# Out-weight multiply of the attention output moved from the Vector engine to GpSimd, interleaved with the row scatter

A Trainium2 kernel in raw Bass, reviewed for correctness before it was run.

## The reference

~~~python
import numpy as np
import jax
import jax.numpy as jnp
def _softmax(x, axis=-1):
    return jax.nn.softmax(x, axis=axis)
def _gelu(x):
    return jax.nn.gelu(x, approximate=True)
def _silu(x):
    return jax.nn.silu(x)
def _sigmoid(x):
    return jax.nn.sigmoid(x)
def _layernorm(x, axis=-1, eps=1e-05):
    m = jnp.mean(x, axis=axis, keepdims=True)
    v = jnp.var(x, axis=axis, keepdims=True)
    return (x - m) / jnp.sqrt(v + eps)
def _scatter_add(tgt, idx, src, axis=0):
    return tgt.at[idx].add(src)
def _segment_sum(src, seg, n):
    return jax.ops.segment_sum(src, seg, n)
kernel_name = 'mk_xattn_ffn_d1_seqx_r4_112bde'
def setup_inputs(seed: int=0):
    np.random.seed(seed)
    _w = jnp.asarray
    def _rec_inputs():
        import jax
        import jax.numpy as jnp
        _rk = jax.random.key(seed)
        x = -0.0005207 + 1.001 * jax.random.normal(jax.random.fold_in(_rk, 1), (32, 128, 256), jnp.float32)
        _lenS = 128 - jax.random.randint(jax.random.fold_in(_rk, 7), (32,), 0, max(1, 128 // 4) + 1, jnp.int32)
        _lenS2 = 128 - jax.random.randint(jax.random.fold_in(_rk, 8), (32,), 0, max(1, 128 // 4) + 1, jnp.int32)
        _ctx_1024P = jax.random.normal(jax.random.fold_in(_rk, 11), (32, 16, 256), jnp.float32)
        _ctx_1024c = jax.random.dirichlet(jax.random.fold_in(_rk, 511), 0.3 * jnp.ones((16,), jnp.float32), (32, 128))
        _ctx_1024t = jnp.einsum('bsk,bkd->bsd', _ctx_1024c, _ctx_1024P)
        _ctx_1024t = _ctx_1024t * jax.lax.rsqrt(jnp.mean(jnp.square(_ctx_1024t)) + 1e-12) * 0.953939
        ctx_1024 = -0.000514642 + 1.00011 * (_ctx_1024t + 0.3 * jax.random.normal(jax.random.fold_in(_rk, 611), (32, 128, 256), jnp.float32))
        return (x, ctx_1024)
    x, ctx_1024 = _rec_inputs()
    def _L0_xattn_setup():
        import jax, jax.numpy as jnp
        import numpy as np
        B, S, E, NH = (1, 512, 256, 8)
        DH = E // NH
        EPS = 1e-06
        LN_EPS = 1e-05
        key = jax.random.key(seed)
        ks = jax.random.split(key, 8)
        q = jax.random.normal(ks[0], (B, S, E), dtype=jnp.float32)
        k = jax.random.normal(ks[1], (B, S, E), dtype=jnp.float32)
        v = jax.random.normal(ks[2], (B, S, E), dtype=jnp.float32)
        scale = 1.0 / np.sqrt(3 * E)
        igate_w = jax.random.normal(ks[3], (NH, 3 * E), dtype=jnp.float32) * scale
        igate_b = jax.random.normal(ks[4], (NH,), dtype=jnp.float32) * 0.1
        fgate_w = jax.random.normal(ks[5], (NH, 3 * E), dtype=jnp.float32) * scale
        fgate_b = jnp.linspace(3.0, 6.0, NH, dtype=jnp.float32)
        out_w = 1.0 + 0.1 * jax.random.normal(ks[6], (E,), dtype=jnp.float32)
        return {'q': q, 'k': k, 'v': v, 'igate_w': igate_w, 'igate_b': igate_b, 'fgate_w': fgate_w, 'fgate_b': fgate_b, 'out_w': out_w}
    _L0_xattn_all = _L0_xattn_setup()
    _L0_xattn_in = {k: v for k, v in _L0_xattn_all.items() if k in ('igate_w', 'igate_b', 'fgate_w', 'fgate_b', 'out_w')}
    del _L0_xattn_all
    def _L0_ffn_setup():
        import jax, jax.numpy as jnp
        import numpy as np
        TOP_K = 2
        key = jax.random.key(seed)
        ks = jax.random.split(key, 6)
        B, S, D, F, E = (2, 512, 256, 1024, 8)
        sd = 1.0 / np.sqrt(D)
        sf = 1.0 / np.sqrt(F)
        return {'x': jax.random.normal(ks[0], (B, S, D), jnp.float32), 'gate_w': jax.random.normal(ks[1], (D, E), jnp.float32) * sd, 'w1': jax.random.normal(ks[2], (E, D, F), jnp.float32) * sd, 'b1': jax.random.normal(ks[3], (E, F), jnp.float32) * 0.01, 'w2': jax.random.normal(ks[4], (E, F, D), jnp.float32) * sf, 'b2': jax.random.normal(ks[5], (E, D), jnp.float32) * 0.01}
    _L0_ffn_all = _L0_ffn_setup()
    _L0_ffn_in = {k: v for k, v in _L0_ffn_all.items() if k in ('gate_w', 'w1', 'b1', 'w2', 'b2')}
    del _L0_ffn_all
    return {'x': x, 'ctx_1024': ctx_1024, 'L0_xattn_igate_w': _L0_xattn_in['igate_w'], 'L0_xattn_igate_b': _L0_xattn_in['igate_b'], 'L0_xattn_fgate_w': _L0_xattn_in['fgate_w'], 'L0_xattn_fgate_b': _L0_xattn_in['fgate_b'], 'L0_xattn_out_w': _L0_xattn_in['out_w'], 'L0_ffn_gate_w': _L0_ffn_in['gate_w'], 'L0_ffn_w1': _L0_ffn_in['w1'], 'L0_ffn_b1': _L0_ffn_in['b1'], 'L0_ffn_w2': _L0_ffn_in['w2'], 'L0_ffn_b2': _L0_ffn_in['b2']}
def reference(x, ctx_1024, L0_xattn_igate_w, L0_xattn_igate_b, L0_xattn_fgate_w, L0_xattn_fgate_b, L0_xattn_out_w, L0_ffn_gate_w, L0_ffn_w1, L0_ffn_b1, L0_ffn_w2, L0_ffn_b2):
    import jax
    import jax.numpy as jnp
    def _L0_xattn_ref(q, k, v, igate_w, igate_b, fgate_w, fgate_b, out_w):
        import jax, jax.numpy as jnp
        import numpy as np
        B, S, E, NH = (1, 512, 256, 8)
        DH = E // NH
        EPS = 1e-06
        LN_EPS = 1e-05
        Bq, Sq, Eq = q.shape
        nh = igate_b.shape[0]
        dh = Eq // nh
        gi = jnp.concatenate([q, k, v], axis=-1)
        ig = (gi @ igate_w.T + igate_b).transpose(0, 2, 1)
        fg = (gi @ fgate_w.T + fgate_b).transpose(0, 2, 1)
        qh = q.reshape(Bq, Sq, nh, dh).transpose(0, 2, 1, 3)
        kh = k.reshape(Bq, Sq, nh, dh).transpose(0, 2, 1, 3)
        vh = v.reshape(Bq, Sq, nh, dh).transpose(0, 2, 1, 3)
        log_f = jax.nn.log_sigmoid(fg)
        cs = jnp.cumsum(log_f, axis=-1)
        diff = cs[..., :, None] - cs[..., None, :]
        mask = jnp.tril(jnp.ones((Sq, Sq), dtype=bool))
        log_fg_mat = jnp.where(mask, diff, -jnp.inf)
        log_D = log_fg_mat + ig[..., None, :]
        max_log_D = jnp.max(log_D, axis=-1, keepdims=True)
        D = jnp.exp(log_D - max_log_D)
        qk = jnp.einsum('bhsd,bhtd->bhst', qh, kh) / jnp.sqrt(jnp.float32(dh))
        C = qk * D
        normalizer = jnp.maximum(jnp.abs(C.sum(-1, keepdims=True)), jnp.exp(-max_log_D))
        h = jnp.einsum('bhst,bhtd->bhsd', C / (normalizer + EPS), vh)
        mean = h.mean(-1, keepdims=True)
        var = ((h - mean) ** 2).mean(-1, keepdims=True)
        hn = (h - mean) / jnp.sqrt(var + LN_EPS)
        hn = hn * out_w.reshape(nh, dh)[None, :, None, :]
        return hn.transpose(0, 2, 1, 3).reshape(Bq, Sq, Eq)
    def _L0_ffn_ref(x, gate_w, w1, b1, w2, b2):
        import jax, jax.numpy as jnp
        import numpy as np
        TOP_K = 2
        B, S, D = x.shape
        T = B * S
        xf = x.reshape(T, D)
        gate_scores = jax.nn.softmax(xf @ gate_w, axis=-1)
        topk_scores, topk_idx = jax.lax.top_k(gate_scores, TOP_K)
        topk_scores = topk_scores / jnp.sum(topk_scores, axis=-1, keepdims=True)
        h = jax.nn.gelu(jnp.einsum('td,edf->etf', xf, w1) + b1[:, None, :], approximate=False)
        y = jnp.einsum('etf,efd->etd', h, w2) + b2[:, None, :]
        tok = jnp.arange(T)
        y_sel = y[topk_idx.T, tok[None, :]]
        out = jnp.einsum('kt,ktd->td', topk_scores.T, y_sel)
        return out.reshape(B, S, D)
    x = x + _L0_xattn_ref(_layernorm(x, axis=-1), ctx_1024, ctx_1024, L0_xattn_igate_w, L0_xattn_igate_b, L0_xattn_fgate_w, L0_xattn_fgate_b, L0_xattn_out_w)
    x = x + _L0_ffn_ref(_layernorm(x, axis=-1), L0_ffn_gate_w, L0_ffn_w1, L0_ffn_b1, L0_ffn_w2, L0_ffn_b2)
    return x
_drawn_inputs = setup_inputs
def setup_inputs(seed=0):
    import zlib
    import numpy as np
    out = dict(_drawn_inputs(seed))
    spreads = {}
    factors = {'L0_xattn_igate_b': 64.0, 'L0_ffn_b1': 8.0, 'L0_ffn_b2': 8.0}
    for name, (base, spread) in spreads.items():
        noise = np.random.default_rng([zlib.crc32(name.encode()), seed]).standard_normal(out[name].shape)
        drawn = base * np.exp(spread * noise) if base else spread * noise
        out[name] = jnp.asarray(drawn.astype(out[name].dtype))
    for name, factor in factors.items():
        out[name] = (out[name] * factor).astype(out[name].dtype)
    return out
~~~

## The kernel before

This version passed the check below.

Parts that the change does not touch are left out, as marked.

~~~python
from contextlib import ExitStack
import concourse.bass as bass
from concourse import mybir
ALU = mybir.AluOpType
ACT = mybir.ActivationFunctionType
AX = mybir.AxisListType.X
F32 = mybir.dt.float32
F16 = mybir.dt.float16
BF16 = mybir.dt.bfloat16
I32 = mybir.dt.int32
P = 128
R = 2 * P
EPS = 1e-6
LN_EPS = 1e-5
BIG = 1e30
HUGE = 1e20
W_SCALE = 64.0
class Chain:
    def __init__(self, sem, per_step):
        self.sem, self.per_step, self.base, self.n = sem, per_step, 0, 0
    def begin(self, step, n=0):
        self.base, self.n = step * self.per_step, n
# ... lines 23 to 32 left out
def build(nc, x, ctx_in, igate_w, igate_b, fgate_w, fgate_b, out_w, gate_w, w1, b1, w2, b2, out):
    NB, S, D = x.shape
    NH = igate_b.shape[0]
    DH = D // NH
    HG = P // DH
    KC = D // P
    NE, _, F = w1.shape
    FC = F // P
    SB = 4
    NSTEP = NB // SB
    T = NB * S
    G = SB * NH
    QK_SCALE = float(DH) ** -0.5
    assert S == P and D == KC * P and NH == KC * HG and NSTEP % 2 == 0
    NT = (2 * T + NE * (R - 1)) // R
    NBIG = 2 * T // R
    NV = 2 * NE
    REGION = T + R
    PAD_ROW = NE * REGION
    TABLE = PAD_ROW + R
    ROW = D + P // 8
    F_TOK, F_REV, F_LESS, F_SECOND = D, D + 1, D + 2, D + 3
    LOOP_TURNS = (NBIG - 3) // 4
    EARLY = 13
    EARLY_STEPS = 5
    LATE = NT - EARLY
    LATE_BIG = NBIG - EARLY
    assert NT == NBIG + NE - 1 and R == 2 * P and NE % 2 == 0
    LOOP_FIRST = EARLY // 4
    assert EARLY_STEPS * SB * S * 2 // R - (NE - 1) >= EARLY and EARLY == 4 * LOOP_FIRST + 1
    HALVES = ((0, 0), (0, 1), (1, 0))
    DVE_NEXT, DVE_GATES, DVE_HERE, DVE_LAST, ACT_NEXT, ACT_HERE, ACT_LAST = 11, 2, 8, 8, 1, 1, 1
    DVE_CHOOSE, DVE_RECORDS = 9, 7
    DVE_SPLIT = 3
# ... lines 67 to 70 left out
    table = nc.dram_tensor("expert_rows", (TABLE, ROW), F32, kind="Internal").ap()
    w1_dram = w1.rearrange("e (k p) f -> (e k) p f", p=P)
    w2_dram = w2.rearrange("e (h c p) d -> (e h) p c d", h=2, p=P)
    NPIECE = NE * 4
    PW = 1024
    assert NPIECE == NB and F == PW and FC * D == 2 * PW
    with ExitStack() as ctx:
        def sb(name, shape, dt=F32):
            return ctx.enter_context(nc.sbuf_tensor(name, shape, dt))
        def sem(name):
            return ctx.enter_context(nc.semaphore(name))
# ... lines 82 to 90 left out
        E = sb("decay_slots", [P, SB, NH, P])
        Hs = sb("h_slots", [P, SB, NH, DH + 1])
        work = sb("work", [P, SB, D])
        stage = sb("weight_stage", [P, 2, PW])
        ident = sb("ident", [P, P])
# ... lines 96 to 106 left out
        parts = sb("three_parts", [3 * G, 2, 2, P], BF16)
        outw = sb("out_w_rows", [P, D])
        gbias = sb("gate_bias_rows", [P, 2, NH])
        wraw = E[0:2 * NH, 0, :, :].rearrange("p a c -> p (a c)")[:, 0:3 * D]
# ... lines 111 to 190 left out
        ps_s = ctx.enter_context(nc.psum_tensor("scores", [P, HG, 512], F32))
        ps_h = ctx.enter_context(nc.psum_tensor("pv", [P, 512], F32))
        ps_m = ctx.enter_context(nc.psum_tensor("gate_bank", [P, 512], F32))
        ps_x = ctx.enter_context(nc.psum_tensor("route_bank", [P, 512], F32))
        ps_t = ctx.enter_context(nc.psum_tensor("turn_bank", [P, 512], F32))
# ... lines 196 to 201 left out
        ps_tot = ps_x[:, 128:128 + NE]
        s_held = sem("held")
        s_const = sem("const_in")
        s_b2 = sem("b2_in")
# ... lines 206 to 241 left out
        s_xb = sem("xf_scale_ready")
        s_ho = sem("h_scaled")
        s_hw = sem("h_weighted")
        s_qn = sem("q_normed")
        s_vc = sem("v_ready")
# ... lines 247 to 288 left out
        SCATTERED = SB * 16
# ... lines 290 to 298 left out
        NEXT_LAST, LAST = divmod(NSTEP - 2, 2), divmod(NSTEP - 1, 2)
        SLOTS_FULL = [(EARLY_STEPS + 1 - n) // 2 for n in range(2)]
        SLOT = (R // P) * ROW
# ... lines 302 to 309 left out
        yo = [v_last[:, b * 2 * D:(b + 1) * 2 * D].rearrange("p (b d) -> p b d", d=D) for b in range(2)]
        yo += [work[:, 2 * b:2 * b + 2, :] for b in range(2)]
        low_homes = [xfn[:, :, :, :].rearrange("p a j w -> p (a j w)")[:, s * 1024:(s + 1) * 1024].bitcast(F16)
                     for s in range(2)]
# ... lines 314 to 316 left out
        NLOW = len(w1_low)
        ps_xt = ps_t
        ps_y = (ps_h, ps_m)
        FQ = FC // 4
# ... lines 321 to 353 left out
        with nc.Block() as block:
            @block.sync
            def _(sp):
                def consts():
                    sp.dma_start(gwr, gate_w.rearrange("(k p) e -> p k e", p=P)).then_inc(s_const, 16)
                    sp.dma_start(outw[:, :], out_w.partition_broadcast(P)).then_inc(s_const, 16)
                    for a, gate in ((0, igate_b), (1, fgate_b)):
                        sp.dma_start(graw[:, a, :], gate.partition_broadcast(P)).then_inc(s_const, 16)
                def weights(step, n):
                    g, half, q = number(step), n % 2, n // 2
                    if n >= 2 or some(step, 1):
                        sp.wait_ge(s_lo, g * 4 + (n - 1))
                        sp.sem_inc(s_held, 1)
                    dst = stage[:, half, :]
                    if half:
                        dst = dst.rearrange("p (c d) -> p c d", d=D)
                    sp.dma_start(dst, (w1_dram, w2_dram)[half][g * 2 + q]).then_inc(s_w[half], 16)
                def load_x(step):
                    g = number(step)
                    if some(step, 1):
                        sp.wait_ge(s_tq, g * SB)
                        sp.sem_inc(s_held, 1)
                    sp.dma_start(xin[:, :, :], xs_dram[g]).then_inc(s_x, 16)
                def load_ctx(step):
                    g = number(step)
                    if some(step, 1):
                        sp.wait_ge(s_tq, g * SB)
                        sp.sem_inc(s_held, 1)
                        sp.wait_ge(s_vm, g * 2)
                        sp.sem_inc(s_held, 1)
                    sp.dma_start(ctxb[:, :, :], ctx_dram[g]).then_inc(s_ctx, 16)
                def load_residual(step):
                    g = number(step)
                    if some(step, 1):
                        sp.wait_ge(s_xf, g * SB)
                        sp.sem_inc(s_held, 1)
                        sp.wait_ge(s_xo, g * 16)
                        sp.sem_inc(s_held, 1)
                    sp.dma_start(xres[:, :, :], xs_dram[g]).then_inc(s_xr, 16)
                def write_x1(step):
                    g = number(step)
                    sp.wait_ge(s_x1, g + 1)
                    sp.sem_inc(s_held, 1)
                    sp.dma_start(out_dram[g], xres[:, :, :]).then_inc(s_xo, 16)
                def body(last, step, nxt, after):
# ... lines 399 to 413 left out
                def clear(row):
                    sp.dma_start(table[row, :].rearrange("(b p) w -> p b w", p=P),
                                 zeros.unsqueeze(1).broadcast_to([P, R // P, ROW])).then_inc(s_clear, 16)
                def first_steps():
                    load_x(S0)
# ... lines 419 to 505 left out
            def _(pool):
                pool.sem_inc(s_af, FREE0)
                pool.memset(ident[:, :], 0.0).then_inc(s_c0, 1)
                pool.memset(tri[:, :], 1.0).then_inc(s_c0, 1)
# ... lines 510 to 517 left out
                                   base=0, pattern=[[1, P]], channel_multiplier=-1).then_inc(s_cp, 1)
                pool.affine_select(out=tri_s[:, :], in_=tri_s[:, :], compare_op=ALU.is_ge, fill=0.0,
                                   base=-1, pattern=[[1, P]], channel_multiplier=-1).then_inc(s_cp, 1)
                pool.memset(ones[:, :], 1.0).then_inc(s_cp, 1)
                pool.memset(low[:, :], -3e38).then_inc(s_cp, 1)
                pool.affine_select(out=never[:, :], in_=never[:, :], compare_op=ALU.is_ge, fill=-BIG,
                                   base=0, pattern=[[1, P]], channel_multiplier=-1).then_inc(s_cp, 1)
                for to, one in ((ident_h, 1.0), (minus_h, -1.0)):
                    pool.affine_select(out=to[:, :], in_=to[:, :], compare_op=ALU.not_equal, fill=one,
                                       base=0, pattern=[[-1, P]], channel_multiplier=1).then_inc(s_cp, 1)
                for n, (to, one) in enumerate(((pick, 1.0), (unpick, -1.0))):
                    for r in range(3):
                        if r:
                            pool.wait_ge(s_pick[n], r)
                        pool.affine_select(out=to[:, :], in_=to[:, :], compare_op=ALU.not_equal, fill=one,
                                           base=-G * r, pattern=[[-1, G]],
                                           channel_multiplier=1).then_inc(s_pick[n], 1)
                heads = centring[:, :].rearrange("p (k e) -> p k e", k=HG)
                pool.affine_select(out=heads, in_=heads, compare_op=ALU.is_ge, fill=0.0, base=0,
                                   pattern=[[-DH, HG], [0, DH]], channel_multiplier=1).then_inc(s_mean, 1)
                pool.wait_ge(s_mean, 1)
                pool.affine_select(out=heads, in_=heads, compare_op=ALU.is_ge, fill=0.0, base=DH - 1,
                                   pattern=[[DH, HG], [0, DH]], channel_multiplier=-1).then_inc(s_mean, 1)
                pool.wait_ge(s_mean, 2)
                pool.affine_select(out=centring[:, :], in_=centring[:, :], compare_op=ALU.not_equal,
                                   fill=1.0 - 1.0 / DH, base=0, pattern=[[-1, P]],
                                   channel_multiplier=1).then_inc(s_cp, 1)
                for p in range(2):
                    pool.memset(vaug[:, p, :, :, DH:DH + 1], 1.0).then_inc(s_cp, 1)
                pool.iota(it_rev[:, :, :], [[0, SB], [-1, NE]], base=NE, channel_multiplier=0).then_inc(s_cp, 1)
                pool.iota(it_base[:, :], [[REGION, NE]], base=0, channel_multiplier=0).then_inc(s_cp, 1)
                pool.iota(tile_i[:, :], [[1, LATE]], base=0, channel_multiplier=0).then_inc(s_cp, 1)
                pool.memset(split_i[:, 0:LATE_BIG - 1], 0.0).then_inc(s_cp, 1)
                pool.iota(split_i[:, LATE_BIG - 1:LATE], [[1, NE // 2], [0, 2]], base=0,
                          channel_multiplier=0).then_inc(s_cp, 1)
                pool.memset(second_i[:, 0:LATE_BIG + 1], 0.0).then_inc(s_cp, 1)
                pool.iota(second_i[:, LATE_BIG + 1:LATE], [[0, NE // 2 - 1], [-P, 2]], base=P,
                          channel_multiplier=0).then_inc(s_cp, 1)
                pool.iota(past_i[:, :], [[P, R // P]], base=1, channel_multiplier=1).then_inc(s_cp, 1)
                for p in range(2):
                    pool.memset(xfn[:, p, :, D:ROW], 0.0).then_inc(s_cp, 1)
                def scatter(step):
                    g = number(step)
                    if some(step, 2):
                        for done in s_sc[step[1]]:
                            pool.wait_ge(done, step[0] * SCATTERED)
                            pool.sem_inc(s_held, 1)
                    else:
                        pool.wait_ge(s_cp, 21)
                    pool.iota(xfn[:, step[1], :, F_TOK].bitcast(I32), [[S, SB]], base=g * SB * S,
                              channel_multiplier=1).then_inc(s_tok, 1)
                    pool.wait_ge(s_tok, g + 1)
                    pool.wait_ge(s_rec, g + 1)
                    pool.sem_inc(s_held, 1)
                    for j in range(SB):
                        for k in range(2):
                            if j:
                                pool.wait_ge(s_sc[step[1]][k], step[0] * SCATTERED + j * 16)
                                pool.sem_inc(s_held, 1)
                            pool.indirect_dma_start(
                                table, bass.IndirectOffsetOnAxis(ap=sloti[:, step[1], j, k:k + 1], axis=0),
                                xfn[:, step[1], j, :], None, bounds_check=TABLE - 1,
                                oob_is_err=False).then_inc(s_sc[step[1]][k], 16)
                def body(last, step, nxt, after):
                    if last is not None:
                        scatter(last)
                def first_steps():
                    scatter(S0)
                first_steps()
                run_steps(body, pool)
                def add_rows(tr):
                    k = tr.slot(-1)
                    for b in range(tr.rows(-1) // P):
                        pool.wait_ge(s_y, tr.t * 2 + (Y0 - 1 + b))
                        pool.sem_inc(s_held, 1)
                        pool.indirect_dma_start(out_rows, bass.IndirectOffsetOnAxis(ap=ids[:, k, b:b + 1], axis=0),
                                                yo[k][:, b, :], None, bounds_check=T - 1, oob_is_err=False,
                                                compute_op=ALU.add).then_inc(s_add, 16)
                    halves = max(tr.t - NBIG, 0) if isinstance(tr.t, int) else 0
                    pool.wait_ge(s_add, tr.t * (16 * 2) - 16 * halves)
                    pool.sem_inc(s_af, 1)
                def turn(tr, first, left):
                    add_rows(tr)
                pool.wait_ge(s_pv, (NSTEP - 1) * SB)
                pool.memset(zeros, 0.0).then_inc(s_zero, 1)
                pool.wait_ge(s_xo, 16 * EARLY_STEPS)
                for n in range(1, 3):
                    add_rows(Turn(0, n))
                scatter(NEXT_LAST)
                for n in range(3, 7):
                    add_rows(Turn(0, n))
                scatter(LAST)
                for n in range(7, EARLY):
                    add_rows(Turn(0, n))
                pool.wait_ge(s_xo, 16 * NSTEP)
                late_turns(pool, turn)
            @block.scalar
            def _(act):
                act.preload_act_table_set("natural_log_exp_and_others")
                for o, gate in ((0, igate_w), (NH, fgate_w)):
                    for r in range(HG):
                        act.dma_start(wraw[o + KC * r:o + KC * r + KC, :], gate[r::HG, :]).then_inc(s_const, 16)
                act.dma_start(b1raw, b1.rearrange("e (c p) -> (e c) p", p=P)).then_inc(s_const, 16)
                def rsqrt_guess(var, ln, y, chain, ready, done, count):
                    act.wait_ge(ready, count)
                    chain.link(act, act.activation(ln, var, ACT.Ln))
                    act.activation(y, ln, ACT.Exp, scale=-0.5).then_inc(done, 1)
                def next_guess(step):
                    c_an.begin(number(step))
# ... lines 627 to 691 left out
                def h_out(step, j):
# ... lines 693 to 697 left out
                    act.activation(Hs[:, j, :, :], h, ACT.Copy)
                    act.activation(work[:, j, :].rearrange("p (h e) -> p h e", h=NH), h[:, :, 0:DH],
                                   ACT.Square).then_inc(s_hev, 1)
                def h_guess(step):
# ... lines 702 to 1001 left out
            def _(pe):
# ... lines 1003 to 1029 left out
                def decay_args(step, j, r):
# ... lines 1031 to 1036 left out
                    pe.matmul(ps_t[:, :], parts[:, step[1], 0, :],
                              pick[:, first:first + HG].unsqueeze(2).broadcast_to([3 * G, HG, P]),
                              start=True, stop=False)
                    for u in range(HG):
                        pe.matmul(ps_t[:, u * P:(u + 1) * P],
                                  unpick[:, first + u:first + u + 1].broadcast_to([3 * G, P]),
                                  parts[:, step[1], 1, :], start=False, stop=False)
                    pe.matmul(ps_t[:, :], ident_h[:, :], never[:, :].unsqueeze(1).broadcast_to([P, HG, P]),
                              start=False, stop=True).then_inc(s_ar, 1)
                def gates(step):
# ... lines 1047 to 1068 left out
                def turn_max(step):
                    g = number(step)
                    pe.wait_ge(s_run, g + 1)
                    pe.sem_inc(s_held, 1)
                    pe.transpose(ps_ab, runs[2 * G:, 1, :], ident[2 * G:3 * G, 2 * G:3 * G]).then_inc(s_ab, 1)
                def scores(step, j):
# ... lines 1075 to 1087 left out
                def stream(n):
                    for _ in range(n):
                        pe.matmul(ps_h[:, :], ident_h[:, :], never[:, :].unsqueeze(1).broadcast_to([P, SB, P]),
                                  start=True, stop=True)
                def stream_between(step, n):
# ... lines 1093 to 1123 left out
                def times_v(step, j):
# ... lines 1125 to 1127 left out
                    for u in range(KC):
                        for k in range(HG):
                            h = u * HG + k
                            if k % 2 == 0:
                                pe.matmul(ps_h[:, P + P + 16:512], ident_h[:, :],
                                          never[:, 0:120].unsqueeze(1).broadcast_to([P, 2, 120]), start=True, stop=True)
                            ins = pe.matmul(ps_h[:, h * (DH + 1):(h + 1) * (DH + 1)], E[:, j, k * KC + u, :],
                                            vaug[:, step[1], j, h, :], start=True, stop=True)
# ... lines 1136 to 1410 left out
                def expert_of(t):
                    return pe.value_load(exi[0:1, bass.ds(t, 1)], min_val=0, max_val=NE - 1)
                def tile_turn(tr, first, left, beside=()):
                    beside = iter(tuple(beside) + (None,) * 8)
                    def routing():
                        op = next(beside)
                        if op is not None:
                            op[0](*op[1:])
# ... lines 1419 to 1441 left out
                previous = expert = coming = None
                pe.sem_inc(s_l2, L20)
                sixth, last = NEXT_LAST, LAST
                scores(last, 3)
# ... lines 1446 to 1466 left out
            def _(dve):
# ... lines 1468 to 1472 left out
                def stats(c, src, parts, mean_var, var_eps, ready):
                    for j in range(SB):
                        c.inc(dve.bn_stats(parts[:, j, :], src[:, j, :]))
                    c.wait(dve)
                    dve.sem_inc(s_held, 1)
                    for j in range(SB):
                        c.inc(dve.bn_aggr(mean_var[:, j, :], parts[:, j, :]))
# ... lines 1480 to 1494 left out
                def gate_bias(step):
# ... lines 1496 to 1498 left out
                    dve.wait_ge(s_gt, g + 1)
                    bias = gbias[:, :, :].rearrange("p a h -> p (a h)").unsqueeze(1).broadcast_to([P, SB, 2 * NH])
                    c_dg.link(dve, dve.scalar_tensor_tensor(
                        out=gs[:, :, :, :].rearrange("p j a h -> p j (a h)"),
# ... lines 1503 to 1512 left out
                def next_a(step):
# ... lines 1514 to 1518 left out
                    c_dg.inc(dve.tensor_copy(csb[:, :], ps_cs))
                    gates_i = gs[:, :, 0, :].unsqueeze(1).broadcast_to([P, 3, SB, NH])
                    sums = ps_cs.rearrange("p (j h) -> p j h", j=SB).unsqueeze(1).broadcast_to([P, 3, SB, NH])
                    dve.tensor_tensor(acol[:, :, :].rearrange("p r (j h) -> p r j h", j=SB), gates_i, sums,
                                      ALU.subtract).then_inc(s_a, 1)
                def running_max(step):
# ... lines 1525 to 1529 left out
                    dve.tensor_copy(runs[:, 0, :], ps_aT).then_inc(s_ac, 1)
                    dve.tensor_tensor_scan(runs[:, 1, :], ps_aT, low[:, :].broadcast_to([3 * G, P]), -3e38, ALU.max,
                                           ALU.max).then_inc(s_run, 1)
                def split(step):
# ... lines 1534 to 1574 left out
                def h_norm(step):
# ... lines 1576 to 1578 left out
                    dve.wait_ge(s_en, g + 1)
                    sq = work[:, :, :].rearrange("p j (h e) -> p (j h) e", h=NH)
                    c.inc(dve.tensor_reduce(ssq[:, :], sq, AX, ALU.add))
                    rows = Hs[:, :, :, DH]
# ... lines 1583 to 1593 left out
                def h_scaled(step):
                    g, c = number(step), c_dh
                    c.begin(g, 5)
                    sq = work[:, :, :].rearrange("p j (h e) -> p (j h) e", h=NH)
                    dve.wait_ge(s_hy, g + 1)
                    refine(c, hv[:, :], hy[:, :], ht[:, :])
                    h = Hs[:, :, :, :].rearrange("p j h e -> p (j h) e")[:, :, 0:DH]
                    dve.tensor_tensor(sq, h, hy[:, :].unsqueeze(2).broadcast_to([P, G, DH]), ALU.mult).then_inc(s_ho, 1)
                    c.end()
                def h_weighted(step):
                    dve.wait_ge(s_ho, number(step) + 1)
                    dve.tensor_tensor(work[:, :, :], work[:, :, :],
                                      outw[:, :].unsqueeze(1).broadcast_to([P, SB, D]), ALU.mult).then_inc(s_hw, 1)
                def x1_of(step):
                    g = number(step)
                    dve.wait_ge(s_hw, g + 1)
                    dve.wait_ge(s_xr, (g + 1) * 16)
                    dve.tensor_tensor(xres[:, :, :], xres[:, :, :], work[:, :, :], ALU.add).then_inc(s_x1, 1)
                def x1_stats(step):
                    g, c = number(step), c_dl
# ... lines 1614 to 1624 left out
                def wide(ap):
                    return ap.unsqueeze(2).broadcast_to([P, SB, NE])
                def choose(step):
                    g, c = number(step), c_cho
# ... lines 1629 to 1650 left out
                def records(step):
# ... lines 1652 to 1660 left out
                    c.link(dve, dve.tensor_tensor(rsum[:, :, :], ps_rank.rearrange("p (j e) -> p j e", j=SB),
                                                  fill[:, :].unsqueeze(1).broadcast_to([P, SB, NE]), ALU.add))
                    c.inc(dve.tensor_tensor(fill[:, :], fill[:, :], ps_tot, ALU.add))
                    for k in range(2):
# ... lines 1665 to 1669 left out
                def early_list():
# ... lines 1671 to 1680 left out
                    c.link(dve, dve.tensor_tensor_scan(end1[:, :], nt1f[:, :], zero1[:, :], 0.0, ALU.add, ALU.add))
                    jw, ew, nw = jf1[:, :].unsqueeze(2), end1[:, :].unsqueeze(1), nt1f[:, :].unsqueeze(1)
                    jw, ew, nw = (a.broadcast_to([P, EARLY, NE]) for a in (jw, ew, nw))
                    c.inc(dve.tensor_tensor(start1[:, :], end1[:, :], nt1f[:, :], ALU.subtract))
                    c.link(dve, dve.tensor_tensor(cmp1, jw, ew, ALU.is_ge))
# ... lines 1686 to 1700 left out
                def constants():
# ... lines 1702 to 1705 left out
                        c_cd.inc(dve.tensor_copy(gbias[:, a, :].rearrange("p (k u) -> p k u", u=KC),
                                                 graw[:, a, :].rearrange("p (u k) -> p k u", u=KC)))
                    c_cd.inc(dve.tensor_copy(b1T[:, :, :], ps_x[:, 256:256 + NE * FC].rearrange("p (e c) -> p e c", e=NE)))
                    c_cd.inc(dve.tensor_copy(revidx[:, :, :], it_rev[:, :, :]))
                    c_cd.inc(dve.tensor_copy(ebase[:, :], it_base[:, :]))
                    c_cd.inc(dve.tensor_copy(fill[:, :], it_base[:, :]))
                    c_cd.wait(dve)
                    c_cd.link(dve, dve.tensor_tensor(wgr[:, KC:2 * KC, :], wgr[:, KC:2 * KC, :],
                                                     wgr[:, 2 * KC:3 * KC, :], ALU.add))
                    c_cd.link(dve, dve.tensor_scalar(wg[:, 0, :, :], wgr[:, 0:2 * KC, :], W_SCALE, None, ALU.mult))
                    c_cd.link(dve, dve.scalar_tensor_tensor(out=wg[:, 1, :, :], in0=wgr[:, 0:2 * KC, :], scalar=W_SCALE,
                                                            in1=wg[:, 0, :, :], op0=ALU.mult, op1=ALU.subtract))
                    c_cd.link(dve, dve.tensor_scalar(gw[:, 0, :, :], gwr, W_SCALE, None, ALU.mult))
                    c_cd.link(dve, dve.scalar_tensor_tensor(out=gw[:, 1, :, :], in0=gwr, scalar=W_SCALE,
                                                            in1=gw[:, 0, :, :], op0=ALU.mult, op1=ALU.subtract))
                    dve.sem_inc(s_cd, 1)
                def body(last, step, nxt, after):
                    if last is not None:
                        x1_norm(last)
                    if step is not None:
                        c_of(step, 2)
                    if after is not None:
                        next_stats(after)
                    if nxt is not None:
                        weights_low(nxt, 0)
                    if after is not None:
                        next_norm(after)
                    if step is not None:
                        c_of(step, 3)
                    if nxt is not None:
                        next_a(nxt)
                        weights_low(nxt, 1)
                        running_max(nxt)
                        split(nxt)
                        max_log_decay(nxt)
                    if step is not None:
                        h_norm(step)
                    if nxt is not None:
                        weights_low(nxt, 2)
                    if step is not None:
                        h_scaled(step)
                        h_weighted(step)
                    if last is not None:
                        choose(last)
                    if after is not None:
                        gate_bias(after)
                    if nxt is not None:
                        c_of(nxt, 0)
                    if after is not None:
                        log_f(after)
                    if step is not None:
                        x1_of(step)
                    if nxt is not None:
                        c_of(nxt, 1)
                        weights_low(nxt, 3)
                    if nxt is not None and after is None:
                        early_counts()
                        early_list()
                        c_of(nxt, 2)
                    if step is not None:
                        x1_stats(step)
                    if last is not None:
                        records(last)
                def first_steps():
                    next_stats(S0)
                    next_norm(S0)
                    weights_low(S0, 0)
                    constants()
                    weights_low(S0, 1)
                    gate_bias(S0)
                    next_stats(S1)
                    log_f(S0)
                    next_a(S0)
                    next_norm(S1)
                    running_max(S0)
                    split(S0)
                    weights_low(S0, 2)
                    max_log_decay(S0)
                    c_of(S0, 0)
                    next_stats(S2)
                    weights_low(S0, 3)
                    c_of(S0, 1)
                    gate_bias(S1)
                    weights_low(S1, 0)
                    next_norm(S2)
                    c_of(S0, 2)
                    log_f(S1)
                    next_a(S1)
                    c_of(S0, 3)
                    weights_low(S1, 1)
                    running_max(S1)
                    split(S1)
                    weights_low(S1, 2)
                    max_log_decay(S1)
                    h_norm(S0)
                    h_scaled(S0)
                    h_weighted(S0)
                    c_of(S1, 0)
                    x1_of(S0)
                    gate_bias(S2)
                    weights_low(S1, 3)
                    x1_stats(S0)
                    c_of(S1, 1)
                    x1_norm(S0)
                    weights_low(S2, 0)
                    log_f(S2)
                    next_stats(S3)
                    next_a(S2)
                    c_of(S1, 2)
                    next_norm(S3)
                    running_max(S2)
                    c_of(S1, 3)
                    split(S2)
                    weights_low(S2, 1)
                    weights_low(S2, 2)
                    h_norm(S1)
                    max_log_decay(S2)
                    h_scaled(S1)
                    h_weighted(S1)
                    x1_of(S1)
                    c_of(S2, 0)
                    choose(S0)
                    gate_bias(S3)
                    x1_stats(S1)
                    c_of(S2, 1)
                    weights_low(S2, 3)
                    log_f(S3)
                    records(S0)
                first_steps()
                run_steps(body, dve)
                def late_list0():
                    c = c_tl
                    big, small, late = slice(0, NE), slice(NE, NV), slice(EARLY, NT)
                    lim2 = lim[:, late]
                    dve.tensor_copy(ends[:, :], fill[:, :]).then_inc(s_end, 1)
                    c.inc(dve.tensor_copy(jf[:, :], tile_i[:, :]))
                    c.inc(dve.tensor_copy(splitf[:, :], split_i[:, :]))
                    c.inc(dve.tensor_copy(secondf[:, :], second_i[:, :]))
                    c.inc(dve.memset(zer, 0.0))
                    c.link(dve, dve.tensor_tensor(cntf[:, big], fill[:, :], base2[:, :], ALU.subtract))
                    c.link(dve, dve.tensor_scalar(cnti[:, big], cntf[:, big], float(P - 1), None, ALU.add))
                    c.inc(dve.tensor_scalar(toti[:, big], cnti[:, big], P.bit_length() - 1, None,
                                            ALU.logical_shift_right))
                    c.link(dve, dve.tensor_scalar(toti[:, small], cnti[:, big], R.bit_length() - 1, None,
                                                  ALU.logical_shift_right))
                    c.inc(dve.tensor_copy(ntf[:, big], toti[:, small]))
                    c.link(dve, dve.tensor_copy(totf[:, big], toti[:, big]))
                    c.inc(dve.scalar_tensor_tensor(out=ntf[:, small], in0=ntf[:, big], scalar=-2.0, in1=totf[:, big],
                                                   op0=ALU.mult, op1=ALU.add))
                def late_list1():
                    c = c_tl
                    big, small, late = slice(0, NE), slice(NE, NV), slice(EARLY, NT)
                    lim2 = lim[:, late]
                    c.inc(dve.tensor_copy(basef[:, big], base2[:, :]))
                    c.inc(dve.scalar_tensor_tensor(out=basef[:, small], in0=ntf[:, big], scalar=float(R),
                                                   in1=base2[:, :], op0=ALU.mult, op1=ALU.add))
                    for span in (big, small):
                        c.inc(dve.tensor_copy(stopf[:, span], fill[:, :]))
                    c.inc(dve.memset(stopf[:, NV:NV + 1], 0.0))
                    c.link(dve, dve.memset(basef[:, NV:NV + 1], float(PAD_ROW)))
                    c.inc(dve.tensor_tensor(dstopf[:, 0:NV], stopf[:, 1:NV + 1], stopf[:, 0:NV], ALU.subtract))
                    c.inc(dve.tensor_tensor(deltaf[:, 0:NV], basef[:, 1:NV + 1], basef[:, 0:NV], ALU.subtract))
                    c.link(dve, dve.tensor_tensor_scan(endf[:, 0:NV], ntf[:, 0:NV], zer[:, 0:NV], 0.0, ALU.add, ALU.add))
                    c.link(dve, dve.tensor_scalar(over[:, :], endf[:, NE - 1:NE], float(LATE_BIG), 0.0, ALU.subtract,
# ... lines 1870 to 1873 left out
                    c.link(dve, dve.tensor_tensor(jf[:, :], jf[:, :], lastf[:, :], ALU.subtract))
                    jw = jf[:, :].unsqueeze(2).broadcast_to([P, LATE, NV])
                    ew, nw = (a[:, 0:NV].unsqueeze(1).broadcast_to([P, LATE, NV]) for a in (endf, ntf))
                    c.link(dve, dve.tensor_tensor(cmpf[:, :, :], jw, ew, ALU.is_ge))
                    c.inc(dve.tensor_tensor(wide_t, cmpf[:, :, :], nw, ALU.mult))
                    c.link(dve, dve.tensor_reduce(exf[:, :], cmpf[:, :, :], AX, ALU.add))
                    c.link(dve, dve.tensor_reduce(pastf[:, :], wide_t, AX, ALU.add))
                def late_list2():
                    c = c_tl
                    big, small, late = slice(0, NE), slice(NE, NV), slice(EARLY, NT)
                    lim2 = lim[:, late]
                    sw, dw = (a[:, 0:NV].unsqueeze(1).broadcast_to([P, LATE, NV]) for a in (dstopf, deltaf))
                    c.link(dve, dve.tensor_tensor(wide_t, cmpf[:, :, :], sw, ALU.mult))
                    c.link(dve, dve.tensor_tensor(cmpf[:, :, :], cmpf[:, :, :], dw, ALU.mult))
# ... lines 1888 to 1931 left out
                def gate_rows(tr, expert):
# ... lines 1933 to 1943 left out
                    if tr.rows(-1) < R:
                        dve.sem_inc(s_yb, 1)
                        dve.wait_ge(s_y, tr.t * 2 + (Y0 - 1))
                        dve.sem_inc(s_y, 1)
                def turn(tr, first, left, beside=()):
                    if first:
                        row_fields(tr, 0)
# ... lines 1951 to 1953 left out
                    if left > 1:
# ... lines 1955 to 1957 left out
                        row_fields(tr, 1)
                    for routing in beside:
                        routing[0](*routing[1:])
                    if left > 0:
# ... lines 1962 to 1967 left out
                def start_of(t):
                    return dve.value_load(exi[0:1, bass.ds(t, 1)], min_val=0, max_val=NE - 1)
                dve.sem_inc(s_y, Y0)
                sixth, last = NEXT_LAST, LAST
                x1_norm(sixth)
# ... lines 1973 to 1978 left out
                h_scaled(last)
                h_weighted(last)
                x1_of(last)
                for q in range(4):
                    split_gelu(Turn(0, 0), q)
# ... lines 1984 to 2002 left out
_INS = ["x", "ctx_1024", "L0_xattn_igate_w", "L0_xattn_igate_b", "L0_xattn_fgate_w", "L0_xattn_fgate_b",
        "L0_xattn_out_w", "L0_ffn_gate_w", "L0_ffn_w1", "L0_ffn_b1", "L0_ffn_w2", "L0_ffn_b2"]
def kernel(**inputs):
# ... lines 2006 to 2010 left out
    for name in _INS:
        a = np.ascontiguousarray(inputs[name])
        arrays[f"in_{name}"] = a
        args.append(nc.dram_tensor(f"in_{name}", a.shape, mybir.dt.from_np(a.dtype), kind="ExternalInput").ap())
    shape = arrays["in_x"].shape
    args.append(nc.dram_tensor("out_rows", shape, F32, kind="ExternalOutput").ap())
# ... lines 2017 to 2020 left out
~~~

## The change

The multiply of the normalised attention output by `out_w` is taken off the busy Vector queue and run on GpSimd, which has spare time between scatter DMAs. GpSimd does steps 0 and 1 ahead of the first scatter. In the steady loop it does each step's multiply just before the last row block of the previous step's scatter. The final step keeps its Vector version in the tail, and `x1_of(S1)` is moved a little later so that the Vector engine has other work while GpSimd multiplies.

~~~diff
--- before.py
+++ after.py
@@ -555,9 +555,14 @@
                           channel_multiplier=0).then_inc(s_cp, 1)
                 pool.iota(past_i[:, :], [[P, R // P]], base=1, channel_multiplier=1).then_inc(s_cp, 1)
                 for p in range(2):
                     pool.memset(xfn[:, p, :, D:ROW], 0.0).then_inc(s_cp, 1)
-                def scatter(step):
+                def h_weighted(step):
+                    pool.wait_ge(s_ho, number(step) + 1)
+                    pool.sem_inc(s_held, 1)
+                    pool.tensor_tensor(work[:, :, :], work[:, :, :],
+                                       outw[:, :].unsqueeze(1).broadcast_to([P, SB, D]), ALU.mult).then_inc(s_hw, 1)
+                def scatter(step, beside=None):
                     g = number(step)
                     if some(step, 2):
                         for done in s_sc[step[1]]:
                             pool.wait_ge(done, step[0] * SCATTERED)
@@ -569,8 +574,10 @@
                     pool.wait_ge(s_tok, g + 1)
                     pool.wait_ge(s_rec, g + 1)
                     pool.sem_inc(s_held, 1)
                     for j in range(SB):
+                        if j == SB - 1 and beside is not None:
+                            h_weighted(beside)
                         for k in range(2):
                             if j:
                                 pool.wait_ge(s_sc[step[1]][k], step[0] * SCATTERED + j * 16)
                                 pool.sem_inc(s_held, 1)
@@ -579,10 +586,12 @@
                                 xfn[:, step[1], j, :], None, bounds_check=TABLE - 1,
                                 oob_is_err=False).then_inc(s_sc[step[1]][k], 16)
                 def body(last, step, nxt, after):
                     if last is not None:
-                        scatter(last)
+                        scatter(last, step)
                 def first_steps():
+                    h_weighted(S0)
+                    h_weighted(S1)
                     scatter(S0)
                 first_steps()
                 run_steps(body, pool)
                 def add_rows(tr):
@@ -1743,9 +1752,8 @@
                     if nxt is not None:
                         weights_low(nxt, 2)
                     if step is not None:
                         h_scaled(step)
-                        h_weighted(step)
                     if last is not None:
                         choose(last)
                     if after is not None:
                         gate_bias(after)
@@ -1798,9 +1806,8 @@
                     weights_low(S1, 2)
                     max_log_decay(S1)
                     h_norm(S0)
                     h_scaled(S0)
-                    h_weighted(S0)
                     c_of(S1, 0)
                     x1_of(S0)
                     gate_bias(S2)
                     weights_low(S1, 3)
@@ -1820,12 +1827,11 @@
                     weights_low(S2, 2)
                     h_norm(S1)
                     max_log_decay(S2)
                     h_scaled(S1)
-                    h_weighted(S1)
-                    x1_of(S1)
                     c_of(S2, 0)
                     choose(S0)
+                    x1_of(S1)
                     gate_bias(S3)
                     x1_stats(S1)
                     c_of(S2, 1)
                     weights_low(S2, 3)
~~~

## The check

The check is the build for the chip, then a run in the instruction-level simulator with its race detector on. The run must end, and the outputs must be finite and agree with the reference within bounds. The ways it can end:

A. it passes
B. a data race: two accesses to the same memory (SBUF, PSUM or DRAM) that nothing orders, a PSUM bank conflict among them
C. a semaphore race: a wait that different increments can meet, or an increment or clear that is not ordered with a wait and can change what the wait sees
D. deadlock or hang: instructions wait on each other for ever, whether the build finds the cycle, the simulator stops, or the run times out
E. NaN or inf turns up in an output or on the way
F. wrong values: finite, but they differ from the reference by more than the check allows
G. a read of memory that was never written or still holds another tile's data, or an access out of bounds
H. the build refuses the kernel: no space, an operand or instruction that the hardware rules do not allow, or a check of the builder such as low-precision accumulation
I. the chip stops the program with an error

## The review, before the run

**Who runs which step.** `NSTEP` is 8. The Vector `first_steps` finishes `records(S0)`, `x1_stats(S1)` and `c_of(S2, 1)`. The first loop trip is therefore last=1, step=2, nxt=3, after=4, and the final trip is last=5, step=6. GpSimd multiplies steps 0 and 1 in `first_steps` and steps 2 to 6 as `beside`. The Vector tail still calls its own `h_weighted(last)` for step 7. That gives eight increments of `s_hw` for eight steps, so the totals agree.

**Order of the new cross-engine edge (least trusted).** `x1_of(step)` begins with `dve.wait_ge(s_hw, g + 1)`. Before the change the Vector engine met that wait with its own earlier instruction. Now only GpSimd can meet it for steps 0 to 6.

GpSimd in the first trip runs `scatter(last, step)` with last=1, step=2:
- It issues the token `iota` and waits for `s_tok`.
- It executes `pool.wait_ge(s_rec, g + 1)`, which is `s_rec >= 2`.
- It then walks j = 0, 1, 2, and only at `j == SB - 1` calls `h_weighted(beside)`, which raises `s_hw` to 3.

The Vector engine in the same trip runs, in program order:
- `h_scaled(S2)`, which raises `s_ho` to 3, then `choose(S1)`, `gate_bias`, `c_of(S3, 0)` and `log_f`.
- `x1_of(S2)`, which waits for `s_hw >= 3`.
- `c_of(S3, 1)`, `weights_low`, `x1_stats(S2)`.
- `records(S1)`, the last call of the body.

The increments inside `records` are not shown. However, `scatter` indexes with `sloti`, and its only wait that can cover those slots is `s_rec`. The slots need `rsum`, which `records` forms from `ps_rank` and `fill`. So the second increment of `s_rec` belongs to `records(S1)`, which lies behind `x1_of(S2)` in the Vector queue.

The values at the stop are `s_hw` = 2 and `s_rec` = 1. The Vector engine needs `s_hw` = 3, which GpSimd raises only after `s_rec` = 2. GpSimd needs `s_rec` = 2, which the Vector engine raises only after `s_hw` = 3. Both queues execute in order, and no visible instruction of any other engine raises either count. The placement would need `records(last)` ahead of `x1_of(step)`, or a multiply ahead of the `s_rec` wait. The diff moves neither in `body`.

**The prologue is sound.** GpSimd runs `h_weighted(S0)` and `h_weighted(S1)` before `scatter(S0)`, so neither depends on `s_rec`. `x1_of(S0)` and the moved `x1_of(S1)` both precede `records(S0)`, and their multiplies need only `s_ho` = 1 and 2. The run should get past this part.

**`work`.** The Vector engine writes it in `h_scaled` and increments `s_ho`. GpSimd waits on `s_ho`, rewrites it and increments `s_hw`. `x1_of` waits on `s_hw` before reading. The waits ahead of ScalarE's `Square`, which reuses it, are in hidden code; completion of `x1_of` remains a sufficient fence if that code uses `s_x1`.

**`outw`.** It is loaded once by DMA on `s_const`. GpSimd has no wait of its own on that semaphore. It inherits the order through `s_ho` if `constants()` waits for the loads, which is hidden.

**Semaphore with two writers.** `s_hw` is raised by GpSimd seven times and by the Vector engine once. `x1_of(6)` waits for 7 before the Vector engine adds the eighth, so no wait can be met by the wrong increment.

**Operands and numerics.** `pool.tensor_tensor` reads SBUF only, fp32, with shape `[P, SB, D]` and a broadcast second input. GpSimd may do this; the Trainium skill's "GPSIMD Engine Reference" forbids it PSUM, which is not used here. The arithmetic is the same product, so values would not change.

**Chances.** A 3%, B 2%, C 1%, D 91%, E 0.5%, F 1%, G 0.5%, H 0.5%, I 0.5%.

Forecast: D

## The result

The version deadlocked.

~~~text
DeadlockException: Deadlock detected!
simulate(): machine quiescent with 46 timeline(s) still parked — deadlock:
  core 0 I-1113: parked on SemWait { wait: SyncWait { sync_type: semaphore, id: 186, ant_name: Some("records_ready"), wait_mode: sem_ge_imm, wait_value: Some(2), wait_reg: None }, receive_overhead_ns: 8 }
  core 0 I-158: parked on SemWait { wait: SyncWait { sync_type: semaphore, id: 124, ant_name: Some("weights_low"), wait_mode: sem_ge_imm, wait_value: Some(16), wait_reg: None }, receive_overhead_ns: 0 }
  core 0 I-18342: parked on SemWait { wait: SyncWait { sync_type: semaphore, id: 143, ant_name: Some("h_weighted"), wait_mode: sem_ge_imm, wait_value: Some(3), wait_reg: None }, receive_overhead_ns: 11 }
  core 0 I-2172: parked on SemWait { wait: SyncWait { sync_type: semaphore, id: 173, ant_name: Some("x1_ready"), wait_mode: sem_ge_imm, wait_value: Some(3), wait_reg: None }, receive_overhead_ns: 8 }
  core 0 I-2173: parked on DeviceAcquire { device: Engine { engine: Activation, component: WAIT_STAGE }, role: OTHER, parts: DeviceParts { mask: 65535, mode: 0 } }
  core 0 I-2175: parked on DeviceAcquire { device: Engine { engine: Activation, component: WAIT_STAGE }, role: OTHER, parts: DeviceParts { mask: 65535, mode: 0 } }
  core 0 I-2177: parked on DeviceAcquire { device: Engine { engine: Activation, component: WAIT_STAGE }, role: OTHER, parts: DeviceParts { mask: 65535, mode: 0 } }
  core 0 I-2179: parked on DeviceAcquire { device: Engine { engine: Activation, component: WAIT_STAGE }, role: OTHER, parts: DeviceParts { mask: 65535, mode: 0 } }
  core 0 I-2181: parked on DeviceAcquire { device: Engine { engine: Activation, component: WAIT_STAGE }, role: OTHER, parts: DeviceParts { mask: 65535, mode: 0 } }
  core 0 I-2183: parked on DeviceAcquire { device: Engine { engine: Activation, component: WAIT_STAGE }, role: OTHER, parts: DeviceParts { mask: 65535, mode: 0 } }
  core 0 I-6159: parked on DeviceAcquire { device: Engine { engine: PE, component: WAIT_STAGE }, role: OTHER, parts: DeviceParts { mask: 65535, mode: 0 } }
  core 0 I-6159: parked on SemWait { wait: SyncWait { sync_type: semaphore, id: 166, ant_name: Some("c_ready"), wait_mode: sem_ge_imm, wait_value: Some(14), wait_reg: None }, receive_overhead_ns: 29 }
  core 0 I-6160: parked on DeviceAcquire { device: Engine { engine: PE, component: WAIT_STAGE }, role: OTHER, parts: DeviceParts { mask: 65535, mode: 0 } }
  core 0 I-6161: parked on DeviceAcquire { device: Engine { engine: PE, component: WAIT_STAGE }, role: OTHER, parts: DeviceParts { mask: 65535, mode: 0 } }
[cut]
~~~

## The repair

A later version passed the same check. Against the failing version:

~~~diff
--- before.py
+++ after.py
@@ -569,35 +569,35 @@
                             pool.sem_inc(s_held, 1)
                     else:
                         pool.wait_ge(s_cp, 21)
                     pool.iota(xfn[:, step[1], :, F_TOK].bitcast(I32), [[S, SB]], base=g * SB * S,
                               channel_multiplier=1).then_inc(s_tok, 1)
                     pool.wait_ge(s_tok, g + 1)
                     pool.wait_ge(s_rec, g + 1)
                     pool.sem_inc(s_held, 1)
                     for j in range(SB):
-                        if j == SB - 1 and beside is not None:
-                            h_weighted(beside)
                         for k in range(2):
+                            if j == SB - 1 and k == 1 and beside is not None:
+                                h_weighted(beside)
                             if j:
                                 pool.wait_ge(s_sc[step[1]][k], step[0] * SCATTERED + j * 16)
                                 pool.sem_inc(s_held, 1)
                             pool.indirect_dma_start(
                                 table, bass.IndirectOffsetOnAxis(ap=sloti[:, step[1], j, k:k + 1], axis=0),
                                 xfn[:, step[1], j, :], None, bounds_check=TABLE - 1,
                                 oob_is_err=False).then_inc(s_sc[step[1]][k], 16)
                 def body(last, step, nxt, after):
                     if last is not None:
-                        scatter(last, step)
+                        scatter(last, None if nxt == LAST else nxt)
                 def first_steps():
                     h_weighted(S0)
                     h_weighted(S1)
-                    scatter(S0)
+                    scatter(S0, S2)
                 first_steps()
                 run_steps(body, pool)
                 def add_rows(tr):
                     k = tr.slot(-1)
                     for b in range(tr.rows(-1) // P):
                         pool.wait_ge(s_y, tr.t * 2 + (Y0 - 1 + b))
                         pool.sem_inc(s_held, 1)
                         pool.indirect_dma_start(out_rows, bass.IndirectOffsetOnAxis(ap=ids[:, k, b:b + 1], axis=0),
                                                 yo[k][:, b, :], None, bounds_check=T - 1, oob_is_err=False,
~~~

## Which parts matter

Each of these was run through the same check:

- only the part of the repair at lines 578 to 581 (from `if j == SB - 1 and beside is not None:`) of the failing version: deadlocked, as before
- only the part of the repair at lines 590 to 590 (from `scatter(last, step)`) of the failing version: deadlocked, as before
- only the part of the repair at lines 594 to 594 (from `scatter(S0)`) of the failing version: failed with a data race ("RaceCondition: Single-core race (core 0) / READ(work) without proper synchronization with prior op WRITE(work) which is Activation instruction #216, but this READ is only synchronized with Activation instructions through #214. / Prior Instruction I-2176 : ACT Activation out=[dt.float32@work_set:[[1024, 128], [1, 256]]] in=[dt.float32@pv_set:[[512, 128], [33, 8], [1, 32]], 0, 1, 0] func=ActivationFunctionType.Square  update:S[h_in_sbuf]++1")
- the repair without its part at lines 578 to 581 (from `if j == SB - 1 and beside is not None:`) of the failing version: passed the check
- the repair without its part at lines 590 to 590 (from `scatter(last, step)`) of the failing version: failed with a data race ("RaceCondition: Single-core race (core 0) / READ(work) without proper synchronization with prior op WRITE(work) which is Activation instruction #216, but this READ is only synchronized with Activation instructions through #214. / Prior Instruction I-2176 : ACT Activation out=[dt.float32@work_set:[[1024, 128], [1, 256]]] in=[dt.float32@pv_set:[[512, 128], [33, 8], [1, 32]], 0, 1, 0] func=ActivationFunctionType.Square  update:S[h_in_sbuf]++1")
- the repair without its part at lines 594 to 594 (from `scatter(S0)`) of the failing version: deadlocked, as before

## Why

**The lines.** The diff takes `h_weighted(step)` out of the Vector `body` and calls it on GpSimd through `scatter(last, step)`. Inside `scatter` the call stands under `if j == SB - 1 and beside is not None:`, behind `pool.wait_ge(s_rec, g + 1)`. The Vector `body` keeps its order: `h_scaled(step)`, later `x1_of(step)`, and as its last call `records(last)`.

**The counts.** GpSimd multiplies S0 and S1 ahead of `scatter(S0)`, so `s_hw` reaches 2. The Vector prologue ends with `records(S0)`, so `s_rec` is 1. The first body trip has last = 1 and step = 2.

- GpSimd, in code order: the wait `s_rec >= 2`, then the row blocks j = 0 to 2, then `h_weighted(S2)`, which would raise `s_hw` to 3.
- Vector, in code order: `x1_of(S2)` with its wait `s_hw >= 3`, then `records(S1)`, which would raise `s_rec` to 2.

Each queue's wait stands ahead of the increment the other queue needs. GpSimd waits for Vector's `records(S1)`, and Vector waits for GpSimd's `h_weighted(S2)`. No shown line of any other engine raises either count.

The message shows both ends: "records_ready" parked at 2 and "h_weighted" parked at 3. No shown line raises `s_rec`, so placing its increment in `records` is an inference; the parked wait shows that the count had not reached 2.

The other semaphore waits that are printed fit a Vector queue stopped at `x1_of(S2)`. "x1_ready" at 3 is raised by `x1_of(S2)`. If each call adds one, the 14th `c_of` is `c_of(S3, 1)` and the 16th `weights_low` is `weights_low(S3, 3)`. Both follow `x1_of(S2)` in `body`.

**The repair.** Two parts are needed for the pass.

- `scatter(S0, S2)` puts the multiply of S2 behind `s_rec >= 1`, which `records(S0)` has already met in the Vector prologue.
- `scatter(last, None if nxt == LAST else nxt)` does the same for later steps. The multiply of step g now sits in `scatter` of g − 2, behind `s_rec >= g - 1`. Vector raises that count at the end of the trip before `x1_of(g)`. The guard for `LAST` fits the Vector tail, which still does step 7 itself.

This cures the order and does not merely silence a check.

**What the part runs decide.** Without `scatter(S0, S2)` the kernel still deadlocks, because nothing multiplies S2 ahead of the wait in `scatter(S1)`.

With `scatter(S0, S2)` but the old `scatter(last, step)`, the deadlock gives way to a race on `work`. S2 is then multiplied twice. By the code, the second multiply comes in `scatter(S1)`, where its wait `s_ho >= 3` was met long before. By then `x1_of(S2)` may have let ScalarE write new squares into `work`. The message names the writer, a `Square` into `work`, but the printed part does not name the reader. That the reader is GpSimd's repeated multiply is inferred.

The part that adds `k == 1` to the condition is not needed. Alone it deadlocks as before, and the repair without it passes. It only lets one more DMA go out before the multiply.

**Not settled.** Whether the `LAST` guard could be dropped was not run by itself. Moving `records(last)` ahead of `x1_of(step)` was not run either.

## On a chip

It would hang on a chip too: the cycle lies in the code's own waits, and the Trainium skill's PSUM page says the VectorE and GpSimdE queues are strict FIFO. The page "Debugging Trainium Hangs" lists an unsatisfiable set of semaphore waits as a cause of hangs. No chip run is shown.

## The review in hindsight

The review was right, in letter and in cause. The deciding step was to write both queues out in program order for the first trip and see that `records(S1)` "lies behind `x1_of(S2)` in the Vector queue", while the GpSimd multiply lies behind the `s_rec` wait.

Its predicted stop, "`s_hw` = 2 and `s_rec` = 1", agrees with the tool's parked waits for 3 and 2; the tool does not print the counts themselves. It inferred the hidden increment of `s_rec` from the use of `sloti` in `scatter` and from `rsum`, which `records` forms, and said that the increments are not shown.

It also saw that the prologue would get through, and it named a multiply ahead of the `s_rec` wait as a way out. The repair takes that way for steps 2 to 6 by multiplying each in an earlier scatter. No real flaw shows in the argument.

## What to carry to other kernels

When work moves from one in-order queue to another, a wait that its own queue used to satisfy becomes a cross-engine edge. For one steady trip, list on both queues every wait that stands before each increment, and look for two waits that each precede the other's increment. Equal totals of increments and waits do not show this.

When moved work is then shifted to another trip, shift the prologue and the loop body together. Here one without the other gave either the same deadlock or a race on the shared buffer.
